# A change to a kernel

A Trainium2 kernel in raw Bass. Each change is traced through the code before it is run; then its result is given, and at the end why.

## The inputs

From the reference program:

~~~python
kernel_name = 'mk_vit_tower_postln_d1_tok_img256_r4_991035'
~~~

The reference program's inputs, by name, type and shape:

~~~text
x: float32 [16, 3, 128, 128]
L0_tok_conv_w: float32 [64, 3, 16, 16]
L0_tok_conv_b: float32 [64]
L0_tok_ln_w: float32 [64]
L0_tok_ln_b: float32 [64]
L0_tok_qkv_w: float32 [192, 64]
L0_tok_qkv_b: float32 [192]
L0_tok_proj_w: float32 [64, 64]
L0_tok_proj_b: float32 [64]
L0_tok_ff_w1: float32 [256, 64]
L0_tok_ff_b1: float32 [256]
L0_tok_ff_w2: float32 [64, 256]
L0_tok_ff_b2: float32 [64]
L0_attn_Wq: float32 [64, 64]
L0_attn_bq: float32 [64]
L0_attn_Wk: float32 [64, 64]
L0_attn_bk: float32 [64]
L0_attn_Wv: float32 [64, 64]
L0_attn_bv: float32 [64]
L0_attn_beta: float32 [2]
L0_ffn_ln1_w: float32 [64]
L0_ffn_ln2_w: float32 [64]
L0_ffn_wq: float32 [64, 64]
L0_ffn_wk: float32 [32, 64]
L0_ffn_wv: float32 [32, 64]
L0_ffn_wo: float32 [64, 64]
L0_ffn_router_w: float32 [8, 64]
L0_ffn_w1: float32 [8, 170, 64]
L0_ffn_w2: float32 [8, 64, 170]
L0_ffn_w3: float32 [8, 170, 64]
~~~

## The kernel

This version passes the check below. Parts that the changes do not touch are left out, as marked.

~~~python
import math
from contextlib import ExitStack
import concourse.bass as bass
from concourse import mybir
ALU = mybir.AluOpType
ACT = mybir.ActivationFunctionType
AX = mybir.AxisListType.X
F32 = mybir.dt.float32
F32R = mybir.dt.float32r
BF16 = mybir.dt.bfloat16
P = 128
B, C, IMG, PATCH = 16, 3, 128, 16
GRID = IMG // PATCH
N = GRID * GRID
D = 64
HALF = 64
COLS = B * N * D // P
HC = COLS // 2
KCH = C * PATCH * PATCH // P
W8 = B // 2
HEADS, HD = 8, 8
SLOTS = HEADS // 2
FF = 256
FH, FHD, FKV = 4, 16, 2
NE, HID = 8, 170
REST = HID - P
PER_REST = P // REST
RESTS = -(-NE // PER_REST)
CH = RESTS + NE
UPBUF = 3
def experts_of(chunk):
    if chunk < RESTS:
        return range(chunk * PER_REST, min((chunk + 1) * PER_REST, NE))
    return range(chunk - RESTS, chunk - RESTS + 1)
DOWN_AT = [D * n for n in range(CH + 1)]
EPS = 1e-5
EPS_RMS = 1e-6
XW = 2 * COLS + D
PAIR = 4 * HC
PACK_A = dict(ident=P, conv_b=1, centring=P, pos=N, ln_w=1, ln_b=1, ln2=1)
PACK_B = dict(ff1=FF, ff1_b=2, ff2=2 * D, ff2_b=1, wq=P, wk=P, wv=P, proj=P, bq=2, bk=1, bv=1, bp=1,
              slot_mask=SLOTS, group_mask=2)
PACK_C = dict(aq=P, ak=P, av=P, abq=1, abk=1, abv=D, beta=2, cosines=2 * N,
              fq=P, fq_turned=P, fk=P, fk_turned=P, fv=2 * FKV * FHD, fo=P, router=NE, rope_cos=N, rope_sin=N,
              causal=2 * N, fhead_mask=FH // 2, rank=NE, ln1=1, pick=2 * NE, pick_rest=2 * RESTS * PER_REST)
PACK_D = dict(up=2 * CH * P)
PACK_E = dict(down=DOWN_AT[CH])
def width(pack):
    return sum(pack.values())
def columns(pack, name):
    at = 0
    for key, n in pack.items():
        if key == name:
            return slice(at, at + n)
        at += n
    raise KeyError(name)
def build(nc, x0, x1, pack_a, pack_b, pack_c, pack_d, pack_e, out):
    with ExitStack() as ctx:
        def sb(name, shape, dt=F32):
            return ctx.enter_context(nc.sbuf_tensor(name, shape, dt))
        made = {}
        def sem(name):
            if name not in made:
                made[name] = ctx.enter_context(nc.semaphore(name))
            return made[name]
        idle_bf = sb("idle_bf", [P, 512], BF16)
        PS = ctx.enter_context(nc.psum_tensor("PS", [P, 8, 512], F32))
        A = sb("pack_a_sb", [P, width(PACK_A)])
        Bp = sb("pack_b_sb", [P, width(PACK_B)])
# ... lines 70 to 74 left out
        def a(name):
            return A[:, columns(PACK_A, name)]
        def b(name):
            return Bp[:, columns(PACK_B, name)]
        def c(name):
            return Cp[:, columns(PACK_C, name)]
# ... lines 81 to 85 left out
        kf = sb("kf", [P, COLS])
# ... lines 87 to 99 left out
        proj_bias = sb("proj_bias", [P, 1])
        h0 = sb("h0", [P, COLS])
        hidden = shared_f[:, :].rearrange("q (m s c) -> q m s c", m=2, s=2)
        f1 = sb("f1", [P, COLS])
# ... lines 104 to 107 left out
        q_groups = sb("q_groups", [P, W8, 2, N])
# ... lines 109 to 114 left out
        bias = sb("bias", [P, N])
# ... lines 116 to 161 left out
        CONSTS = (1.0, EPS, EPS_RMS, EPS_RMS * EPS, -1.0)
        def const(value):
            n = CONSTS.index(value)
            return consts[:, n:n + 1]
        def tiles(t):
            return t[:, :].rearrange("q (t d) -> q t d", d=D)
        def half(t, g):
            return t[:, g * HC:(g + 1) * HC]
        def vo_part(h2, p, g):
            return vo[HALF * h2:HALF * h2 + HALF, p, 4 * g:4 * g + 4, :, h2, 0:HD]
        def vo3_part(h2, p, g):
            return vo3[HALF * h2:HALF * h2 + HALF, p, 4 * g:4 * g + 4, :, h2, 0:FHD]
        SCORE_BANKS = (6, 2)
        TURNED_BANKS = ((1, 4), (3, 7))
        UP_BANKS = ((2, 6), (1, 3), (0, 5))
        DOWN_BANKS = (4, 7, 1, 3, 4, 7, 1, 3)
        REST_SPREAD_BANKS = (1, 3, 2, 6, 2, 6)
        LOGITS_BANK = 4
        ROUTED_BANK = 7
        SPREAD_BANKS = (0, 5, 0, 5, 2, 6, 2, 6)
        FINAL_BANKS = (0, 5)
        REST_BANKS = (4, 7)
        HIGH_AFTER = 1
        PARTS_AT = 5
        ROUTE_AT = 6
        ROUTE_TURN = 2 * CH - 2
        CENTRED_BANKS = (6, 7)
        QKV_BANKS = ((0, 1, 4), (6, 7, 5))
        FFN1_BANKS = (6, 1)
        block = ctx.enter_context(nc.Block())
        @block.sync
        def _(sp):
            for n in range(KCH // 2):
                sp.dma_start(x0_sb[:, n, :], x0[n]).then_inc(sem(f"x_loaded0_{n}"), 16)
            sp.dma_start(A[:, :], pack_a).then_inc(sem("pack_a_loaded"), 16)
            sp.dma_start(Bp[:, :], pack_b).then_inc(sem("pack_b_loaded"), 16)
            for n in range(KCH // 2):
                sp.dma_start(x1_sb[:, n, :], x1[n]).then_inc(sem(f"x_loaded1_{n}"), 16)
            sp.dma_start(up_w[:, :], pack_d).then_inc(sem("up_w_loaded"), 16)
            sp.dma_start(Cp[:, :], pack_c).then_inc(sem("pack_c_loaded"), 16)
            sp.dma_start(down_w[:, :], pack_e).then_inc(sem("down_w_loaded"), 16)
            rows = out.rearrange("(s u p) n d -> s (p n) u d", s=2, p=2)
            for g in range(2):
                sp.wait_ge(sem("out_normed"), g + 1)
                sp.dma_start(rows[0][:, 2 * g:2 * g + 2], tiles(out_sb).rearrange("q (u s) d -> q u s d", s=2)[:, 2 * g:2 * g + 2, 0])\
                    .then_inc(sem("stored"), 16)
            sp.wait_ge(sem("stored"), 64)
        @block.tensor
        def _(pe):
            mm, tp = nc.tensor.matmul, nc.tensor.transpose
            ident = a("ident")
            def stay_awake(n, bank, cols=512):
                for _ in range(n):
                    mm(PS[:, bank, 0:cols], idle_bf[:, 0:P], idle_bf[:, 0:cols], start=True, stop=True)
            def conv_products(g, n):
                pe.wait_ge(sem(f"x_loaded{g}_{n}"), 16)
                piece = x1_sb if g else x0_sb
                for k in range(2):
                    for s in range(2):
                        m = mm(PS[HALF * s:HALF * s + HALF, 4 + g, 0:HC], x0_sb[:, n, PAIR + k * D:PAIR + (k + 1) * D],
                               piece[:, n, (2 * k + s) * HC:(2 * k + s + 1) * HC],
                               start=(n == 0 and k == 0), stop=(n == KCH // 2 - 1 and k == 1))
                if n == KCH // 2 - 1:
                    m.then_inc(sem(f"conv_summed{g}"), 1)
            def centre_embedding(g):
                pe.wait_ge(sem(f"emb_ready{g}"), 1)
                for u in (2 * g, 2 * g + 1):
                    t = mm(PS[:, CENTRED_BANKS[g], (u % 2) * P:(u % 2 + 1) * P], emb[:, u * P:(u + 1) * P], a("centring"),
                           start=True, stop=True)
                t.then_inc(sem("emb_centred"), 1)
            def turn_embedding(g):
                pe.wait_ge(sem("ln0_normed"), g + 1)
                for u in (2 * g, 2 * g + 1):
                    t = tp(PS[:, 4 + g, (u % 2) * P:(u % 2 + 1) * P], normed[:, u * P:(u + 1) * P], ident)
                t.then_inc(sem("emb_turned"), 1)
            def ffn_up(name, src, u_banks, g):
                pe.wait_ge(sem(name + "_in"), g + 1)
                for m in range(2):
                    for s in range(2):
                        r = slice(HALF * s, HALF * s + HALF)
                        t = mm(PS[:, u_banks[g] + s, m * HC:(m + 1) * HC], b("ff1")[r, m * P:(m + 1) * P],
                               src[r, g * HC:(g + 1) * HC], start=True, stop=True)
                t.then_inc(sem(name + "_up"), 1)
            def ffn_down(name, g, bank):
                for m in range(2):
                    pe.wait_ge(sem(name + "_gelu"), 2 * g + m + 1)
                    for s in range(2):
                        r = slice(HALF * s, HALF * s + HALF)
                        t = mm(PS[r, bank, 0:HC], b("ff2")[:, m * D:(m + 1) * D],
                               hidden[:, m, s, g * HC:(g + 1) * HC], start=(m == 0), stop=(m == 1))
                t.then_inc(sem(name + "_down"), 1)
            def values(src, w, wide, bank, g):
                for u in (2 * g, 2 * g + 1):
                    at = (u % 2) * 2 * wide
                    t = mm(PS[:, bank, at:at + 2 * wide], src[:, u * P:(u + 1) * P], w, start=True, stop=True)
                return t
            def queries_keys_values1(g):
                q_bank, k_bank, v_bank = QKV_BANKS[g]
                pe.wait_ge(sem(f"f1_ready{g}"), 1)
                mm(PS[:, q_bank, 0:HC], b("wq"), half(f1, g), start=True, stop=True).then_inc(sem("q1_mm"), 1)
                mm(PS[:, k_bank, 0:HC], b("wk"), half(f1, g), start=True, stop=True).then_inc(sem("k1_mm"), 1)
                values(f1, b("wv"), D, v_bank, g).then_inc(sem("v1_mm"), 1)
            def scores1(w):
                if w % 4 == 0:
                    pe.wait_ge(sem("q1_act"), w // 4 + 1)
                    pe.wait_ge(sem("k1_act"), w // 4 + 1)
                    pe.wait_ge(sem("k1_dve"), 3 * (w // 4 + 1))
                if w >= 2:
                    pe.wait_ge(sem("att1_shifted"), w - 1)
                if w == 2:
                    pe.wait_ge(sem("q1_act"), 2)
                    pe.wait_ge(sem("kf_ready"), 2)
                for s in range(2):
                    r = slice(HALF * s, HALF * s + HALF)
                    t = mm(PS[:, SCORE_BANKS[w % 2] + s, 0:HC], q_groups[r, w].rearrange("q h n -> q (h n)"),
                           k_slots[r, w].rearrange("q h n -> q (h n)"), start=True, stop=True)
                t.then_inc(sem("att1_scores"), 1)
            def turn1(w):
                pe.wait_ge(sem("att1_shifted"), w + 1)
                if w >= 2:
                    pe.wait_ge(sem("att1_probs"), w - 1)
                for ch in range(4):
                    t = tp(PS[:, w % 2, ch * P:(ch + 1) * P], shifted[:, w % 2, ch * P:(ch + 1) * P], ident)
                t.then_inc(sem("att1_turned"), 1)
            def mix1(w):
                if w % 4 == 0:
                    pe.wait_ge(sem("v1_act"), w // 4 + 1)
                    pe.wait_ge(sem("v1_dve"), w // 4 + 1)
                pe.wait_ge(sem("att1_probs"), w + 1)
                wide = 2 * (HD + 1)
                for s in range(2):
                    r = slice(HALF * s, HALF * s + HALF)
                    for ch in range(4):
                        at = ((w % 4) * 4 + ch) * wide
                        col = (2 * s + ch % 2) * P + (ch // 2) * HALF
                        t = mm(PS[r, 4 + w // 4, at:at + wide], probs[:, w % 2, col:col + HALF],
                               vo[:, w % 2, (w // 2) * 2 + s, ch].rearrange("q e d -> q (e d)"), start=True, stop=True)
                t.then_inc(sem("att1_mixed"), 1)
            def mixed_to_features(name, bank, g):
                pe.wait_ge(sem(name + "_divided"), g + 1)
                for w in range(4 * g, 4 * g + 4):
                    for s in range(2):
                        r = slice(HALF * s, HALF * s + HALF)
                        t = mm(PS[r, bank, (w % 4) * N:(w % 4 + 1) * N], on[r, w, :], ident[r, r], start=True, stop=True)
                t.then_inc(sem(name + "_back"), 1)
            def project1(g):
                pe.wait_ge(sem("att1_ready"), g + 1)
                mm(PS[:, 2 + g, 0:HC], b("proj"), half(attended, g),
                   start=True, stop=True).then_inc(sem("proj_mm"), 1)
            pe.wait_ge(sem("idle_made"), 1)
            stay_awake(7, 3)
            conv_products(0, 0)
            stay_awake(1, 3)
            conv_products(0, 1)
            stay_awake(1, 3)
            conv_products(0, 2)
            stay_awake(2, 3, 256)
            pe.wait_ge(sem("pack_a_loaded"), 16)
            centre_embedding(0)
            stay_awake(1, 3)
            conv_products(1, 0)
            pe.wait_ge(sem("pack_b_loaded"), 16)
            mm(PS[:, 2, 0:1], b("proj"), b("bv"), start=True, stop=True).then_inc(sem("proj_bv"), 1)
            stay_awake(1, 3)
            conv_products(1, 1)
            turn_embedding(0)
            stay_awake(1, 3)
            conv_products(1, 2)
            ffn_up("ffn1", h0, (0, 2), 0)
            stay_awake(1, 3)
            centre_embedding(1)
            ffn_down("ffn1", 0, FFN1_BANKS[0])
            stay_awake(2, 3, 256)
            queries_keys_values1(0)
            stay_awake(1, 3)
            turn_embedding(1)
            stay_awake(1, 3)
            pe.wait_ge(sem("proj_bias_made"), 1)
            ffn_up("ffn1", h0, (0, 2), 1)
            pe.wait_ge(sem("vo_set"), 3)
            scores1(0)
            stay_awake(1, 1)
            ffn_down("ffn1", 1, FFN1_BANKS[1])
            scores1(1)
            turn1(0)
            queries_keys_values1(1)
            turn1(1)
            mix1(0)
            scores1(2)
            for w in range(3, W8):
                scores1(w)
                turn1(w - 1)
                mix1(w - 2)
            stay_awake(2, 6)
            turn1(W8 - 1)
            mix1(W8 - 2)
            mixed_to_features("att1", 0, 0)
            mix1(W8 - 1)
            project1(0)
            mixed_to_features("att1", 1, 1)
            stay_awake(1, 7)
            project1(1)
            ffn_up("ffn2", h2, (4, 0), 0)
            ffn_up("ffn2", h2, (4, 0), 1)
            for g in range(2):
                ffn_down("ffn2", g, 6 + g)
            def turn2(g):
                pe.wait_ge(sem("att2_shifted"), g + 1)
                for u in (2 * g, 2 * g + 1):
                    t = tp(PS[:, 4 * g + 1, (u % 2) * P:(u % 2 + 1) * P], s2_shift[:, u * P:(u + 1) * P], ident)
                t.then_inc(sem("att2_turned"), 1)
# ... lines 373 to 392 left out
            for g in range(2):
                values(h3, c("av"), D, 4 * g + 2, g).then_inc(sem("v2_mm"), 1)
            turn2(1)
            for g in range(2):
# ... lines 397 to 425 left out
            def scores3(g, hg):
                mm(PS[:, 4 * g + hg, :], ident_bf[:, :], causal_bf[:, :], start=True, stop=True, skip_group_check=True)
                pe.wait_ge(sem("q3_ready"), g + 1)
                pe.wait_ge(sem("k3_ready"), g + 1)
                for w in range(4 * g, 4 * g + 4):
                    for s in range(2):
                        rows = slice(HALF * s + 32 * hg, HALF * s + 32 * hg + 32)
                        t = mm(PS[HALF * s:HALF * s + HALF, 4 * g + hg, (w % 4) * P:(w % 4 + 1) * P],
                               q3[rows, w * N:(w + 1) * N], k3_heads[rows, w].rearrange("q h n -> q (h n)"),
                               start=False, stop=True, skip_group_check=True)
                t.then_inc(sem("att3_scores"), 1)
            def turn3(i):
                if i >= 2:
                    pe.wait_ge(sem("att3_probs"), i - 1)
                pe.wait_ge(sem("att3_shifted"), i + 1)
                for n in range(4):
                    t = tp(PS[:, 2 + 4 * (i % 2), n * P:(n + 1) * P], shifted[:, i % 2, n * P:(n + 1) * P], ident)
                t.then_inc(sem("att3_turned"), 1)
# ... lines 444 to 457 left out
            def open3(g):
                mm(PS[:, 4 * g, 0:HC], ident, half(h4, g), start=True, stop=True, skip_group_check=True)
            pe.wait_ge(sem("masks_made"), 2)
            def values3(g):
                values(h4f, c("fv"), FKV * FHD, 3 + 4 * g, g).then_inc(sem("v3_mm"), 1)
            def output3(g):
                pe.wait_ge(sem("att3_ready"), g + 1)
                for u in (2 * g, 2 * g + 1):
                    t = mm(PS[:, 4 * g, (u % 2) * P:(u % 2 + 1) * P], attended3[:, u * P:(u + 1) * P], c("fo"),
                           start=False, stop=True, skip_group_check=True)
                t.then_inc(sem("fo_mm"), 1)
            def parts_to_features(g):
                pe.wait_ge(sem("parts_ready"), g + 1)
                for s in range(2):
                    for u in (2 * g, 2 * g + 1):
                        t = tp(PS[:, TURNED_BANKS[s][g], (u % 2) * P:(u % 2 + 1) * P], parts[:, 2 * u + s].rearrange("q l d -> q (l d)"), ident)
                t.then_inc(sem("parts_turned"), 1)
# ... lines 475 to 496 left out
            def router_products():
                pe.wait_ge(sem("router_made"), 3)
                for t8 in range(8):
                    u, s = t8 // 2, t8 % 2
                    t = mm(PS[:, LOGITS_BANK, t8 * 2 * NE:(t8 + 1) * 2 * NE], xf[:, u // 2, s, (u % 2) * P:(u % 2 + 1) * P],
                           router_parts[:, :, :].rearrange("q l e -> q (l e)"), start=True, stop=True)
                t.then_inc(sem("logits_mm"), 1)
            def routes_to_rows():
                pe.wait_ge(sem("route_split"), 1)
                for u in range(4):
                    t = mm(PS[:, ROUTED_BANK, u * P:(u + 1) * P],
                           route_parts[:, u].rearrange("q c l k -> q (c l k)"), ident,
                           start=True, stop=True)
                t.then_inc(sem("routes_turned"), 1)
            def half_ready(g):
                pe.wait_ge(sem("xf_ready0"), g + 1)
                pe.wait_ge(sem("xf_ready1"), g + 1)
            pe.wait_ge(sem("up_split"), 2)
            half_ready(0)
            for n in range(2 * CH):
# ... lines 517 to 530 left out
                for v in range(2):
                    at = (2 * ch + v) * P
                    up = PS[:, UP_BANKS[n % UPBUF][v], :]
                    mm(up, up_hi[:, at:at + P], moving, start=True, stop=False)
                    mm(up, up_lo[:, at:at + P], moving, start=False, stop=True).then_inc(sem("up_mm"), 1)
            def expert_down(e, bank, tok):
                pe.wait_ge(sem("hh_ready"), CH + RESTS + e + 1)
                ch = RESTS + e
                for s in range(2):
                    t = mm(PS[HALF * s:HALF * s + HALF, bank, tok], down_w[:, DOWN_AT[ch]:DOWN_AT[ch] + D], hh[:, ch, s, tok],
                           start=True, stop=True)
                t.then_inc(sem("down_mm"), 1)
            def rests_down(g):
                pe.wait_ge(sem("expert_weighted"), 5 + g)
                tok = slice(g * HC, (g + 1) * HC)
                for ch in range(RESTS):
                    for s in range(2):
                        t = mm(PS[HALF * s:HALF * s + HALF, REST_BANKS[g], tok], down_w[:, DOWN_AT[ch]:DOWN_AT[ch] + D], hh[:, ch, s, tok],
                               start=(ch == 0), stop=(ch == RESTS - 1))
                t.then_inc(sem("rest_mm"), 1)
            def spread_routes(e):
                rows = slice(4 * NE * (e % 4), 4 * NE * (e % 4 + 1))
                mm(PS[:, SPREAD_BANKS[e], :], pick[rows, e, :], route_rows[rows, :], start=True, stop=True)\
                    .then_inc(sem("routes_spread"), 1)
            def spread_rests(t, group):
                rows = slice(4 * NE * group, 4 * NE * (group + 1))
                mm(PS[0:PER_REST * REST, REST_SPREAD_BANKS[t], :], pick_rest[rows, t, :], route_rows[rows, :], start=True, stop=True)\
                    .then_inc(sem("rests_spread"), 1)
            def open_final(g):
                pe.wait_ge(sem("h45_centred"), g + 1)
                mm(PS[:, FINAL_BANKS[g], 0:HC], ident, half(h45, g), start=True, stop=True, skip_group_check=True)
            def turn_into_final(src, g):
                for u in (2 * g, 2 * g + 1):
                    t = mm(PS[:, FINAL_BANKS[g], (u % 2) * P:(u % 2 + 1) * P], src[:, u * P:(u + 1) * P], ident,
                           start=False, stop=True, skip_group_check=True)
                return t
# ... lines 567 to 615 left out
        def _(act):
            f = nc.scalar.activation
            def bring_table(func):
                f(table_use[:, :], const(1.0), func)
            def roots(name, dst, factor, eps):
                for g in range(2):
                    act.wait_ge(sem(name + "_sq_sum"), g + 1)
                    f(dst[:, 4 * g:4 * g + 4], sq_sums[:, 4 * g:4 * g + 4], ACT.Sqrt, scale=factor, bias=const(eps))\
                        .then_inc(sem(name + "_std"), 1)
            def squares_of(name, ready, count, src):
                for g in range(2):
                    act.wait_ge(sem(ready), count[g])
                    f(half(squares, g), half(src, g), ACT.Square).then_inc(sem(name + "_squared"), 1)
            def gelus(name, u_banks, g):
                act.wait_ge(sem(name + "_up"), g + 1)
                for m in range(2):
                    f(hidden[:, m, :, g * HC:(g + 1) * HC],
                      PS[:, u_banks[g]:u_banks[g] + 2, m * HC:(m + 1) * HC],
                      ACT.Gelu_apprx_tanh, bias=b("ff1_b")[:, m:m + 1]).then_inc(sem(name + "_gelu"), 1)
            act.wait_ge(sem("consts_made"), 1)
            bring_table(ACT.Sqrt)
            def squares0(g):
                act.wait_ge(sem("emb_centred"), g + 1)
                f(half(squares, g), PS[:, CENTRED_BANKS[g], 0:HC], ACT.Square).then_inc(sem("ln0_squared"), 1)
            act.wait_ge(sem("pack_a_loaded"), 16)
            act.wait_ge(sem("conv_summed0"), 1)
            f(half(emb, 0), PS[:, 4, 0:HC], ACT.Identity, bias=a("conv_b")).then_inc(sem("emb_ready0"), 1)
            squares0(0)
            act.wait_ge(sem("ln0_sq_sum"), 1)
            f(std[:, 0:4], sq_sums[:, 0:4], ACT.Sqrt, scale=1.0 / D, bias=const(EPS)).then_inc(sem("ln0_std"), 1)
            bring_table(ACT.Gelu_apprx_tanh)
            act.wait_ge(sem("pack_b_loaded"), 16)
            gelus("ffn1", (0, 2), 0)
            squares0(1)
            act.wait_ge(sem("ffn1_down"), 1)
            f(half(f1, 0), PS[:, FFN1_BANKS[0], 0:HC], ACT.Identity, bias=b("ff2_b")).then_inc(sem("f1_ready0"), 1)
            def queries1(g):
                act.wait_ge(sem("q1_mm"), g + 1)
                for h in range(2):
                    t = f(q_groups[:, 4 * g:4 * g + 4, h, :], PS[:, QKV_BANKS[g][0], 0:HC].rearrange("q (w n) -> q w n", n=N), ACT.Identity,
                          scale=b("group_mask")[:, h:h + 1], bias=b("bq")[:, h:h + 1])
                t.then_inc(sem("q1_act"), 1)
            def last_slot1(g):
                act.wait_ge(sem("kf_ready"), g + 1)
                f(k_slots[:, 4 * g:4 * g + 4, SLOTS - 1, :], half(kf, g).rearrange("q (w n) -> q w n", n=N), ACT.Copy,
                  scale=b("slot_mask")[:, SLOTS - 1:SLOTS]).then_inc(sem("k1_act"), 1)
            def values1(g):
                act.wait_ge(sem("v1_mm"), g + 1)
                src = PS[HALF:P, 4 + g, 0:HC].rearrange("q (t c e d) -> q t c e d", t=4, c=4, e=2)
                for h2_ in range(2):
                    t = f(vo_part(h2_, 1, g), src[:, :, :, h2_, :], ACT.Copy)
                t.then_inc(sem("v1_act"), 1)
            queries1(0)
            last_slot1(0)
            act.wait_ge(sem("vo_set"), 3)
            values1(0)
            gelus("ffn1", (0, 2), 1)
            bring_table(ACT.Exp)
            scale1 = float(HD) ** -0.5
            for w in range(W8):
                act.wait_ge(sem("att1_turned"), w + 1)
                if w >= 2:
                    act.wait_ge(sem("att1_mixed"), w - 1)
                f(probs[:, w % 2, :], PS[:, w % 2, :], ACT.Exp, scale=scale1).then_inc(sem("att1_probs"), 1)
                if w == 0:
# ... lines 681 to 683 left out
                if w == 2:
                    values1(1)
            for g in range(2):
                act.wait_ge(sem("att1_back"), g + 1)
# ... lines 688 to 718 left out
            def values3(g):
                act.wait_ge(sem("v3_mm"), g + 1)
                for h2_ in range(2):
                    for p in range(2):
                        src = PS[HALF * p:HALF * (p + 1), 3 + 4 * g, 0:P].rearrange(
                            "q (t c d) -> q t c d", t=4, c=FKV)
                        t = f(vo3_part(h2_, p, g), src, ACT.Copy)
                t.then_inc(sem("v3_ready"), 1)
            def probabilities3(i):
                act.wait_ge(sem("att3_turned"), i + 1)
                if i >= 2:
                    act.wait_ge(sem("att3_mixed"), i - 1)
                f(probs[:, i % 2, :], PS[:, 2 + 4 * (i % 2), :], ACT.Exp, scale=scale3).then_inc(sem("att3_probs"), 1)
            def attended_copy3(g):
                act.wait_ge(sem("att3_back"), g + 1)
                f(half(attended3, g), PS[:, 3 + 4 * g, 0:HC], ACT.Copy).then_inc(sem("att3_ready"), 1)
            def squares3(g):
                act.wait_ge(sem("fo_mm"), g + 1)
                f(half(squares, g), PS[:, 4 * g, 0:HC], ACT.Square, scale=float(D) ** -0.5).then_inc(sem("rms2_squared"), 1)
            def high_part(g):
                act.wait_ge(sem("rms2_normed"), g + 1)
                f(parts[:, 4 * g:4 * g + 4, 0, :].bitcast(F32R), tiles(h5n)[:, 4 * g:4 * g + 4], ACT.Copy)\
                    .then_inc(sem("high_ready"), 1)
            def turned_copy(g):
                act.wait_ge(sem("parts_turned"), g + 1)
                f(xf[:, g, 1, :], PS[:, TURNED_BANKS[1][g], 0:HC], ACT.Copy).then_inc(sem("xf_ready1"), 1)
# ... lines 745 to 794 left out
        def _(pool):
# ... lines 796 to 812 left out
            pool.wait_ge(sem("ln0_sq_sum"), 2)
            g_.tensor_scalar(std[:, 4:8], sq_sums[:, 4:8], 1.0 / D, EPS, ALU.mult, ALU.add).then_inc(sem("ln0_above"), 1)
            pool.wait_ge(sem("ln0_above"), 1)
            g_.tensor_tensor(rstd[:, 4:8], std[:, 4:8], minus_half[:, 4:8], ALU.pow).then_inc(sem("ln0_rstd"), 1)
            pool.wait_ge(sem("pack_a_loaded"), 16)
            pool.wait_ge(sem("pack_c_loaded"), 16)
            g_.tensor_scalar(router_s[:, :], c("router"), a("ln2"), None, ALU.mult).then_inc(sem("router_made"), 1)
            pool.wait_ge(sem("router_made"), 1)
            g_.tensor_copy(router_parts[:, 0], router_s[:, :]).then_inc(sem("router_made"), 1)
# ... lines 822 to 827 left out
            for g in range(2):
                pool.wait_ge(sem("rope_q"), g + 1)
                g_.tensor_tensor(half(q3, g), half(rope[:, 2], g), half(rope[:, 3], g), ALU.add).then_inc(sem("q3_ready"), 1)
            for g in range(2):
                at = slice(4 * g, 4 * g + 4)
                pool.wait_ge(sem("rms2_sq_sum"), g + 1)
                g_.tensor_scalar(std_rms[:, at], sq_sums[:, at], EPS_RMS, None, ALU.add).then_inc(sem("rms2_above"), 1)
                pool.wait_ge(sem("rms2_above"), g + 1)
                g_.tensor_tensor(rstd_rms[:, at], std_rms[:, at], minus_half[:, at], ALU.pow).then_inc(sem("rms2_rstd"), 1)
            g_.tensor_copy(pick_rest[:, :, :].rearrange("k t (n j) -> k (t n) j", n=PER_REST),
                           c("pick_rest").unsqueeze(2).to_broadcast([P, 2 * RESTS * PER_REST, REST]))
# ... lines 839 to 841 left out
            def pair(dst, x0, x1, op):
                return g_.tensor_tensor(small[dst][:, :, :], small[x0][:, :, :], x1, op)
            def spread(name):
                return few[name][:, :].unsqueeze(2).to_broadcast([P, 8, NE])
# ... lines 846 to 868 left out
        def _(ve):
            v = nc.vector
            def block_sums(name, w, n):
                v.reduce_sum(means[:, 0:n], w.rearrange("q (n d) -> q n d", d=D), AX).then_inc(sem(name + "_sum"), 1)
            def less_means(name, w, n):
                blocks = w.rearrange("q (n d) -> q n d", d=D)
                ve.wait_ge(sem(name + "_sum"), 1)
                return v.scalar_tensor_tensor(out=blocks, in0=means[:, 0:n].unsqueeze(2).to_broadcast([P, n, D]),
                                              scalar=-1.0 / D, in1=blocks, op0=ALU.mult, op1=ALU.add)
            def centre(name, w, n):
                block_sums(name, w, n)
                return less_means(name, w, n)
            def sum_squares(name, g):
                ve.wait_ge(sem(name + "_squared"), g + 1)
                v.reduce_sum(sq_sums[:, 4 * g:4 * g + 4], tiles(squares)[:, 4 * g:4 * g + 4], AX)\
                    .then_inc(sem(name + "_sq_sum"), 1)
            def invert(name, g, dst, src):
                ts = slice(4 * g, 4 * g + 4)
                ve.wait_ge(sem(name + "_std"), g + 1)
                v.reciprocal(dst[:, ts], src[:, ts]).then_inc(sem(name + "_rstd"), 1)
            def scale(name, g, dst, src, by):
                ts = slice(4 * g, 4 * g + 4)
                ve.wait_ge(sem(name + "_rstd"), g + 1)
                return v.tensor_tensor(tiles(dst)[:, ts], tiles(src)[:, ts], by[:, ts].unsqueeze(2).to_broadcast([P, 4, D]),
                                       ALU.mult)
            def normalised0(g):
                ts = slice(4 * g, 4 * g + 4)
                ve.wait_ge(sem("ln0_rstd"), g + 1)
                v.tensor_tensor(tiles(normed)[:, ts], PS[:, CENTRED_BANKS[g], 0:HC].rearrange("q (t d) -> q t d", d=D),
                                rstd[:, ts].unsqueeze(2).to_broadcast([P, 4, D]), ALU.mult).then_inc(sem("ln0_normed"), 1)
            def place0(g):
                ve.wait_ge(sem("emb_turned"), g + 1)
                v.scalar_tensor_tensor(out=half(h0, g).rearrange("q (w n) -> q w n", n=N),
                                       in0=PS[:, 4 + g, 0:HC].rearrange("q (w n) -> q w n", n=N), scalar=a("ln_w"),
                                       in1=pos_b[:, :].unsqueeze(1).to_broadcast([P, W8 // 2, N]),
                                       op0=ALU.mult, op1=ALU.add).then_inc(sem("ffn1_in"), 1)
            def centre_values2():
                centre("av", c("av"), 2).then_inc(sem("v2_centred"), 1)
                ve.wait_ge(sem("v2_centred"), 1)
                centre("abv", c("abv"), 1).then_inc(sem("v2_centred"), 1)
            def make_bias():
                v.tensor_scalar(q2_bias[:, :], c("abq"), float(D) ** -0.5, None, ALU.mult)
                v.tensor_scalar(bias[:, :], c("cosines")[:, N:2 * N], c("beta")[:, 1:2], None, ALU.mult)\
                    .then_inc(sem("bias_made"), 1)
                ve.wait_ge(sem("bias_made"), 1)
                v.scalar_tensor_tensor(out=bias[:, :], in0=c("cosines")[:, 0:N], scalar=c("beta")[:, 0:1], in1=bias[:, :],
                                       op0=ALU.mult, op1=ALU.add).then_inc(sem("bias_made"), 1)
            def keys1(g):
                ve.wait_ge(sem("k1_mm"), g + 1)
                v.tensor_scalar(half(kf, g), PS[:, QKV_BANKS[g][1], 0:HC], b("bk"), None, ALU.add).then_inc(sem("kf_ready"), 1)
            def first_slots1(g, slots):
                ve.wait_ge(sem("kf_ready"), g + 1)
                for h in slots:
                    t = v.tensor_scalar(k_slots[:, 4 * g:4 * g + 4, h, :], half(kf, g).rearrange("q (w n) -> q w n", n=N),
                                        b("slot_mask")[:, h:h + 1], None, ALU.mult)
                t.then_inc(sem("k1_dve"), len(slots))
            def values1(g):
                ve.wait_ge(sem("v1_mm"), g + 1)
                src = PS[0:HALF, 4 + g, 0:HC].rearrange("q (t c e d) -> q t c e d", t=4, c=4, e=2)
                for h2_ in range(2):
                    t = v.tensor_copy(vo_part(h2_, 0, g), src[:, :, :, h2_, :])
                t.then_inc(sem("v1_dve"), 1)
            def shift(name, rows, n):
                ve.wait_ge(sem(name + "_scores"), n + 1)
                if n >= 2:
                    ve.wait_ge(sem(name + "_turned"), n - 1)
                tops = top[:, n % 2, :].rearrange("q (b h) -> q b h", b=2)
                v.reduce_max(tops, rows, AX).then_inc(sem(name + "_top"), 1)
                ve.wait_ge(sem(name + "_top"), n + 1)
                v.tensor_tensor(shifted[:, n % 2, :].rearrange("q (b h n) -> q b h n", b=2, n=N), rows,
                                tops.unsqueeze(3).to_broadcast([P, 2, 4, N]), ALU.subtract)\
                    .then_inc(sem(name + "_shifted"), 1)
            def divide(name, bank, g, heads, size):
                ve.wait_ge(sem(name + "_mixed"), (4 if name == "att1" else 2) * (g + 1))
                mix = PS[:, bank, 0:4 * heads * (size + 1)].rearrange("q (w h d) -> q w h d", w=4, h=heads)
                rec = r1[:, 4 * g:4 * g + 4, 0:heads]
                v.reciprocal(rec, mix[:, :, :, size]).then_inc(sem(name + "_recip"), 1)
                ve.wait_ge(sem(name + "_recip"), g + 1)
                v.tensor_tensor(on[:, 4 * g:4 * g + 4, :].rearrange("q w (h d) -> q w h d", h=heads), mix[:, :, :, 0:size],
                                rec.unsqueeze(3).to_broadcast([P, 4, heads, size]), ALU.mult)\
                    .then_inc(sem(name + "_divided"), 1)
            ve.wait_ge(sem("pack_a_loaded"), 16)
            v.tensor_scalar(pos_b[:, :], a("pos"), a("ln_b"), None, ALU.add).then_inc(sem("pos_b_made"), 1)
            sum_squares("ln0", 0)
            ve.wait_ge(sem("pack_b_loaded"), 16)
            ve.wait_ge(sem("proj_bv"), 1)
            v.tensor_tensor(proj_bias[:, :], PS[:, 2, 0:1], b("bp"), ALU.add).then_inc(sem("proj_bias_made"), 1)
            invert("ln0", 0, rstd, std)
            normalised0(0)
            ve.wait_ge(sem("pos_b_made"), 1)
            place0(0)
            ve.wait_ge(sem("conv_summed1"), 1)
            v.tensor_scalar(half(emb, 1), PS[:, 5, 0:HC], a("conv_b"), None, ALU.add).then_inc(sem("emb_ready1"), 1)
            sum_squares("ln0", 1)
            normalised0(1)
            keys1(0)
            place0(1)
            first_slots1(0, range(3))
            for w in range(W8):
                bank = SCORE_BANKS[w % 2]
                shift("att1", PS[:, bank:bank + 2, 0:HC].rearrange("q b (h n) -> q b h n", n=N), w)
                if w == 0:
                    ve.wait_ge(sem("vo_set"), 3)
                    values1(0)
                    ve.wait_ge(sem("ffn1_down"), 2)
                    v.tensor_scalar(half(f1, 1), PS[:, FFN1_BANKS[1], 0:HC], b("ff2_b"), None, ALU.add).then_inc(sem("f1_ready1"), 1)
                if w == 1:
                    keys1(1)
                    first_slots1(1, range(1))
                if w == 2:
                    first_slots1(1, range(1, 3))
                if w == 3:
                    values1(1)
                if w == 4:
                    ve.wait_ge(sem("pack_c_loaded"), 16)
                    centre_values2()
                if w == 5:
# ... lines 986 to 988 left out
            ve.wait_ge(sem("up_w_loaded"), 16)
            v.tensor_scalar(up_hi[:, :], up_w[:, :], a("ln2"), None, ALU.mult).then_inc(sem("up_high"), 1)
            divide("att1", 5, 1, HEADS, HD)
            ve.wait_ge(sem("proj_bias_made"), 1)
            ve.wait_ge(sem("up_high"), 1)
            for g in range(2):
                ve.wait_ge(sem("proj_mm"), g + 1)
                v.scalar_tensor_tensor(out=half(h2, g), in0=PS[:, 2 + g, 0:HC], scalar=proj_bias[:, 0:1],
                                       in1=half(h0, g), op0=ALU.add, op1=ALU.add).then_inc(sem("ffn2_in"), 1)
                up = slice(g * CH * P, (g + 1) * CH * P)
                v.scalar_tensor_tensor(out=up_lo[:, up], in0=up_w[:, up], scalar=a("ln2"), in1=up_hi[:, up].bitcast(F32),
# ... lines 1000 to 1003 left out
            for g in range(2):
                ve.wait_ge(sem("ffn2_down"), g + 1)
                v.scalar_tensor_tensor(out=half(h3, g), in0=PS[:, 6 + g, 0:HC], scalar=b("ff2_b"),
                                       in1=half(h2, g), op0=ALU.add, op1=ALU.add).then_inc(sem("h3_ready"), 1)
            for g in range(2):
                ve.wait_ge(sem("k2_mm"), g + 1)
                v.tensor_scalar(half(k2, g), PS[:, 4 * g + 1, 0:HC], c("abk"), None, ALU.add).then_inc(sem("k2_dve"), 1)
            for g in range(2):
                ts = slice(4 * g, 4 * g + 4)
# ... lines 1013 to 1018 left out
            for g in range(2):
                ve.wait_ge(sem("v2_mm"), g + 1)
                v.tensor_tensor(v2[:, 4 * g:4 * g + 4, 0:D], PS[:, 4 * g + 2, 0:HC].rearrange("q (t d) -> q t d", d=D),
                                c("abv").unsqueeze(1).to_broadcast([P, 4, D]), ALU.add).then_inc(sem("v2_ready"), 1)
            less_means("down", down_w[:, :], DOWN_AT[CH] // D).then_inc(sem("down_centred"), 1)
            for g in range(2):
# ... lines 1025 to 1033 left out
            for g in range(2):
                ve.wait_ge(sem("h3_turned"), g + 1)
                ve.wait_ge(sem("o2_ready"), g + 1)
                v.tensor_tensor(half(sum2, g), PS[:, 4 * g + 3, 0:HC], half(o2, g), ALU.add).then_inc(sem("ln1_in"), 1)
            for g in range(2):
                sum_squares("ln1", g)
# ... lines 1040 to 1048 left out
            for g in range(2):
                cols = slice(g * HC, (g + 1) * HC)
                for n in range(4):
# ... lines 1052 to 1056 left out
                    if n == 1:
                        t.then_inc(sem("rope_k"), 1)
                        ve.wait_ge(sem("rope_k"), g + 1)
                        v.tensor_tensor(half(kr, g), rope[:, 0, cols], rope[:, 1, cols], ALU.add).then_inc(sem("kr_ready"), 1)
                t.then_inc(sem("rope_q"), 1)
            def shift3(i):
                g, hg = i // 2, i % 2
                shift("att3", PS[:, 4 * g + hg, :].rearrange("q (b h n) -> q b h n", b=2, n=N), i)
            def normalised(g):
                ts = slice(4 * g, 4 * g + 4)
                ve.wait_ge(sem("rms2_rstd"), g + 1)
                v.tensor_tensor(tiles(h5n)[:, ts], PS[:, 4 * g, 0:HC].rearrange("q (t d) -> q t d", d=D),
                                rstd_rms[:, ts].unsqueeze(2).to_broadcast([P, 4, D]), ALU.mult).then_inc(sem("rms2_normed"), 1)
            def low_part(g):
                ts = slice(4 * g, 4 * g + 4)
                ve.wait_ge(sem("high_ready"), g + 1)
                v.tensor_tensor(parts[:, ts, 1, :], tiles(h5n)[:, ts], parts[:, ts, 0, :], ALU.subtract)\
                    .then_inc(sem("parts_ready"), 1)
            def turned_copy(g):
                ve.wait_ge(sem("parts_turned"), g + 1)
                v.tensor_copy(xf[:, g, 0, :], PS[:, TURNED_BANKS[0][g], 0:HC]).then_inc(sem("xf_ready0"), 1)
            def residual(g):
                v.tensor_tensor(half(h45, g), PS[:, 4 * g, 0:HC], half(h4, g), ALU.add).then_inc(sem("h45_ready"), 1)
            shift3(0)
            shift3(1)
# ... lines 1082 to 1091 left out
            def spread(name):
                return few[name][:, :].unsqueeze(2).to_broadcast([P, 8, NE])
# ... lines 1094 to 1098 left out
            def top_of(dst, src):
                return v.reduce_max(few[dst][:, :], small[src][:, :, :], AX)
            def sum_of(dst, src):
                return v.reduce_sum(few[dst][:, :], small[src][:, :, :], AX)
            for n in range(2 * CH):
# ... lines 1104 to 1152 left out
                if n == ROUTE_AT + 10:
                    ve.wait_ge(routed, 11)
                    v.scalar_tensor_tensor(out=few["total_eps"][:, :], in0=few["sum"][:, :], scalar=1e-9, in1=few["total"][:, :],
                                           op0=ALU.mult, op1=ALU.add).then_inc(routed, 1)
                    ve.wait_ge(routed, 12)
                    v.reciprocal(few["rtotal"][:, :], few["total_eps"][:, :]).then_inc(routed, 1)
# ... lines 1159 to 1162 left out
                if n in (ROUTE_AT + 13, ROUTE_AT + 14):
# ... lines 1164 to 1166 left out
                    v.scalar_tensor_tensor(out=tiles(h45)[:, ts], in0=means[:, ts].unsqueeze(2).to_broadcast([P, 4, D]),
                                           scalar=-1.0 / D, in1=tiles(h45)[:, ts], op0=ALU.mult, op1=ALU.add).then_inc(sem("h45_centred"), 1)
            def weight_rest(t):
                used = REST * len(experts_of(t // 2))
                ve.wait_ge(sem("rests_spread"), t + 1)
                v.tensor_tensor(hh[0:used, t // 2, t % 2, :], PS[0:used, REST_SPREAD_BANKS[t], :], hh[0:used, t // 2, t % 2, :], ALU.mult)\
                    .then_inc(sem("rest_weighted"), 1)
# ... lines 1174 to 1207 left out
def layouts(np, t):
    def w(name):
        return np.asarray(t[name])
    def both(m):
        return np.concatenate([m, m], axis=0)
    def diag(m):
        n = m.shape[1]
        z = np.zeros((P, 2 * n), np.float32)
        z[:D, :n] = m
        z[D:, n:] = m
        return z
    def col(vec):
        return both(vec.reshape(D, 1))
    def row(vec):
        return np.broadcast_to(vec.reshape(1, -1), (P, vec.size))
    def pack(names, parts):
        assert {k: v.shape[1] for k, v in parts.items()} == names, \
            {k: v.shape for k, v in parts.items() if v.shape[1] != names.get(k)}
        return np.ascontiguousarray(np.concatenate([parts[k] for k in names], axis=1))
# ... lines 1227 to 1239 left out
    pack_b = pack(PACK_B, dict(
        ff1=both(w("L0_tok_ff_w1").T), ff1_b=w("L0_tok_ff_b1").reshape(2, P).T,
        ff2=w("L0_tok_ff_w2").T.reshape(2, P, D).transpose(1, 0, 2).reshape(P, 2 * D), ff2_b=col(w("L0_tok_ff_b2")),
        wq=diag(qkv[0:D].T), wk=diag(qkv[D:2 * D].T), wv=diag(qkv[2 * D:].T), proj=diag(w("L0_tok_proj_w").T),
        bq=np.where(feature // HD // SLOTS == np.arange(2)[None, :], col(qkv_b[0:D]), np.float32(0)), bk=col(qkv_b[D:2 * D]), bv=col(qkv_b[2 * D:]), bp=col(w("L0_tok_proj_b")),
        slot_mask=(feature // HD % SLOTS == np.arange(SLOTS)[None, :]).astype(np.float32),
# ... lines 1246 to 1256 left out
    wq = w("L0_ffn_wq").reshape(FH, FHD, D)
    wk = w("L0_ffn_wk").reshape(FKV, FHD, D)[[h // (FH // FKV) for h in range(FH)]]
    spread_row, rest_col = np.arange(P)[:, None], np.arange(2 * RESTS * PER_REST)[None, :]
    causal = np.where(n[:, None] >= n[None, :], 0.0, -1e30).astype(np.float32)
    pack_c = pack(PACK_C, dict(
# ... lines 1262 to 1267 left out
        rope_cos=both(np.tile(cos, (FH, 1))), rope_sin=both(np.tile(sign * sin, (FH, 1))),
        causal=both(np.tile(causal, (1, 2))),
# ... lines 1270 to 1287 left out
def kernel(**inputs):
# ... lines 1289 to 1293 left out
    for name, arr in layouts(np, inputs).items():
        arrays[name + "_dram"] = arr
        args.append(nc.dram_tensor(name + "_dram", arr.shape, mybir.dt.from_np(arr.dtype), kind="ExternalInput").ap())
    args.append(nc.dram_tensor("out_dram", (B, N, D), F32, kind="ExternalOutput").ap())
# ... lines 1298 to 1301 left out
~~~

## The check

Each version is built for the chip and then run in the instruction-level simulator with its race detector on. The run must end, and the outputs must be finite and agree with the reference within bounds. A version can fail by a data race, a semaphore race, a deadlock, NaN or inf, wrong values, a read of memory that it has not written, or a refusal by the build. The simulator fills memory that was never written with NaN and refuses most reads of bytes that still belong to an earlier tile.

## Change 1, to the kernel above

~~~diff
--- before.py
+++ after.py
@@ -186,7 +186,7 @@
         ROUTE_AT = 6
         ROUTE_TURN = 2 * CH - 2
         CENTRED_BANKS = (6, 7)
-        QKV_BANKS = ((0, 1, 4), (6, 7, 5))
+        QKV_AT = (((0, 0), (1, 0), (4, 0)), ((1, 0), (5, HC), (5, 0)))
         FFN1_BANKS = (6, 1)
         block = ctx.enter_context(nc.Block())
         @block.sync
@@ -194,9 +194,9 @@
             for n in range(KCH // 2):
                 sp.dma_start(x0_sb[:, n, :], x0[n]).then_inc(sem(f"x_loaded0_{n}"), 16)
             sp.dma_start(A[:, :], pack_a).then_inc(sem("pack_a_loaded"), 16)
-            sp.dma_start(Bp[:, :], pack_b).then_inc(sem("pack_b_loaded"), 16)
             for n in range(KCH // 2):
                 sp.dma_start(x1_sb[:, n, :], x1[n]).then_inc(sem(f"x_loaded1_{n}"), 16)
+            sp.dma_start(Bp[:, :], pack_b).then_inc(sem("pack_b_loaded"), 16)
             sp.dma_start(up_w[:, :], pack_d).then_inc(sem("up_w_loaded"), 16)
             sp.dma_start(Cp[:, :], pack_c).then_inc(sem("pack_c_loaded"), 16)
             sp.dma_start(down_w[:, :], pack_e).then_inc(sem("down_w_loaded"), 16)
@@ -255,12 +255,13 @@
                     at = (u % 2) * 2 * wide
                     t = mm(PS[:, bank, at:at + 2 * wide], src[:, u * P:(u + 1) * P], w, start=True, stop=True)
                 return t
-            def queries_keys_values1(g):
-                q_bank, k_bank, v_bank = QKV_BANKS[g]
+            def queries_keys1(g):
+                (q_bank, q_at), (k_bank, k_at), _ = QKV_AT[g]
                 pe.wait_ge(sem(f"f1_ready{g}"), 1)
-                mm(PS[:, q_bank, 0:HC], b("wq"), half(f1, g), start=True, stop=True).then_inc(sem("q1_mm"), 1)
-                mm(PS[:, k_bank, 0:HC], b("wk"), half(f1, g), start=True, stop=True).then_inc(sem("k1_mm"), 1)
-                values(f1, b("wv"), D, v_bank, g).then_inc(sem("v1_mm"), 1)
+                mm(PS[:, q_bank, q_at:q_at + HC], b("wq"), half(f1, g), start=True, stop=True).then_inc(sem("q1_mm"), 1)
+                mm(PS[:, k_bank, k_at:k_at + HC], b("wk"), half(f1, g), start=True, stop=True).then_inc(sem("k1_mm"), 1)
+            def values1(g):
+                values(f1, b("wv"), D, 4 + g, g).then_inc(sem("v1_mm"), 1)
             def scores1(w):
                 if w % 4 == 0:
                     pe.wait_ge(sem("q1_act"), w // 4 + 1)
@@ -268,9 +269,6 @@
                     pe.wait_ge(sem("k1_dve"), 3 * (w // 4 + 1))
                 if w >= 2:
                     pe.wait_ge(sem("att1_shifted"), w - 1)
-                if w == 2:
-                    pe.wait_ge(sem("q1_act"), 2)
-                    pe.wait_ge(sem("kf_ready"), 2)
                 for s in range(2):
                     r = slice(HALF * s, HALF * s + HALF)
                     t = mm(PS[:, SCORE_BANKS[w % 2] + s, 0:HC], q_groups[r, w].rearrange("q h n -> q (h n)"),
@@ -278,6 +276,8 @@
                 t.then_inc(sem("att1_scores"), 1)
             def turn1(w):
                 pe.wait_ge(sem("att1_shifted"), w + 1)
+                if w == 1:
+                    pe.wait_ge(sem("q1_act"), 2)
                 if w >= 2:
                     pe.wait_ge(sem("att1_probs"), w - 1)
                 for ch in range(4):
@@ -318,41 +318,36 @@
             stay_awake(2, 3, 256)
             pe.wait_ge(sem("pack_a_loaded"), 16)
             centre_embedding(0)
-            stay_awake(1, 3)
             conv_products(1, 0)
+            conv_products(1, 1)
+            turn_embedding(0)
+            conv_products(1, 2)
             pe.wait_ge(sem("pack_b_loaded"), 16)
             mm(PS[:, 2, 0:1], b("proj"), b("bv"), start=True, stop=True).then_inc(sem("proj_bv"), 1)
+            ffn_up("ffn1", h0, (0, 2), 0)
+            centre_embedding(1)
+            stay_awake(1, 3, 256)
+            ffn_down("ffn1", 0, FFN1_BANKS[0])
             stay_awake(1, 3)
-            conv_products(1, 1)
-            turn_embedding(0)
-            stay_awake(1, 3)
-            conv_products(1, 2)
-            ffn_up("ffn1", h0, (0, 2), 0)
-            stay_awake(1, 3)
-            centre_embedding(1)
-            ffn_down("ffn1", 0, FFN1_BANKS[0])
-            stay_awake(2, 3, 256)
-            queries_keys_values1(0)
-            stay_awake(1, 3)
+            queries_keys1(0)
             turn_embedding(1)
-            stay_awake(1, 3)
+            values1(0)
             pe.wait_ge(sem("proj_bias_made"), 1)
             ffn_up("ffn1", h0, (0, 2), 1)
             pe.wait_ge(sem("vo_set"), 3)
             scores1(0)
-            stay_awake(1, 1)
             ffn_down("ffn1", 1, FFN1_BANKS[1])
             scores1(1)
             turn1(0)
-            queries_keys_values1(1)
+            scores1(2)
+            queries_keys1(1)
+            values1(1)
+            mix1(0)
             turn1(1)
-            mix1(0)
-            scores1(2)
             for w in range(3, W8):
                 scores1(w)
                 turn1(w - 1)
                 mix1(w - 2)
-            stay_awake(2, 6)
             turn1(W8 - 1)
             mix1(W8 - 2)
             mixed_to_features("att1", 0, 0)
@@ -626,9 +621,11 @@
                 for g in range(2):
                     act.wait_ge(sem(ready), count[g])
                     f(half(squares, g), half(src, g), ACT.Square).then_inc(sem(name + "_squared"), 1)
-            def gelus(name, u_banks, g):
+            def gelus(name, u_banks, g, between=None):
                 act.wait_ge(sem(name + "_up"), g + 1)
                 for m in range(2):
+                    if m == 1 and between:
+                        between()
                     f(hidden[:, m, :, g * HC:(g + 1) * HC],
                       PS[:, u_banks[g]:u_banks[g] + 2, m * HC:(m + 1) * HC],
                       ACT.Gelu_apprx_tanh, bias=b("ff1_b")[:, m:m + 1]).then_inc(sem(name + "_gelu"), 1)
@@ -645,14 +642,13 @@
             f(std[:, 0:4], sq_sums[:, 0:4], ACT.Sqrt, scale=1.0 / D, bias=const(EPS)).then_inc(sem("ln0_std"), 1)
             bring_table(ACT.Gelu_apprx_tanh)
             act.wait_ge(sem("pack_b_loaded"), 16)
-            gelus("ffn1", (0, 2), 0)
-            squares0(1)
+            gelus("ffn1", (0, 2), 0, lambda: squares0(1))
             act.wait_ge(sem("ffn1_down"), 1)
             f(half(f1, 0), PS[:, FFN1_BANKS[0], 0:HC], ACT.Identity, bias=b("ff2_b")).then_inc(sem("f1_ready0"), 1)
             def queries1(g):
                 act.wait_ge(sem("q1_mm"), g + 1)
                 for h in range(2):
-                    t = f(q_groups[:, 4 * g:4 * g + 4, h, :], PS[:, QKV_BANKS[g][0], 0:HC].rearrange("q (w n) -> q w n", n=N), ACT.Identity,
+                    t = f(q_groups[:, 4 * g:4 * g + 4, h, :], PS[:, QKV_AT[g][0][0], 0:HC].rearrange("q (w n) -> q w n", n=N), ACT.Identity,
                           scale=b("group_mask")[:, h:h + 1], bias=b("bq")[:, h:h + 1])
                 t.then_inc(sem("q1_act"), 1)
             def last_slot1(g):
@@ -671,6 +667,8 @@
             values1(0)
             gelus("ffn1", (0, 2), 1)
             bring_table(ACT.Exp)
+            act.wait_ge(sem("ffn1_down"), 2)
+            f(half(f1, 1), PS[:, FFN1_BANKS[1], 0:HC], ACT.Identity, bias=b("ff2_b")).then_inc(sem("f1_ready1"), 1)
             scale1 = float(HD) ** -0.5
             for w in range(W8):
                 act.wait_ge(sem("att1_turned"), w + 1)
@@ -915,7 +913,10 @@
                                        op0=ALU.mult, op1=ALU.add).then_inc(sem("bias_made"), 1)
             def keys1(g):
                 ve.wait_ge(sem("k1_mm"), g + 1)
-                v.tensor_scalar(half(kf, g), PS[:, QKV_BANKS[g][1], 0:HC], b("bk"), None, ALU.add).then_inc(sem("kf_ready"), 1)
+                bank, at = QKV_AT[g][1]
+                if g == 1:
+                    ve.wait_ge(sem("v1_mm"), 2)
+                v.tensor_scalar(half(kf, g), PS[:, bank, at:at + HC], b("bk"), None, ALU.add).then_inc(sem("kf_ready"), 1)
             def first_slots1(g, slots):
                 ve.wait_ge(sem("kf_ready"), g + 1)
                 for h in slots:
@@ -950,9 +951,6 @@
             ve.wait_ge(sem("pack_a_loaded"), 16)
             v.tensor_scalar(pos_b[:, :], a("pos"), a("ln_b"), None, ALU.add).then_inc(sem("pos_b_made"), 1)
             sum_squares("ln0", 0)
-            ve.wait_ge(sem("pack_b_loaded"), 16)
-            ve.wait_ge(sem("proj_bv"), 1)
-            v.tensor_tensor(proj_bias[:, :], PS[:, 2, 0:1], b("bp"), ALU.add).then_inc(sem("proj_bias_made"), 1)
             invert("ln0", 0, rstd, std)
             normalised0(0)
             ve.wait_ge(sem("pos_b_made"), 1)
@@ -960,6 +958,9 @@
             ve.wait_ge(sem("conv_summed1"), 1)
             v.tensor_scalar(half(emb, 1), PS[:, 5, 0:HC], a("conv_b"), None, ALU.add).then_inc(sem("emb_ready1"), 1)
             sum_squares("ln0", 1)
+            ve.wait_ge(sem("pack_b_loaded"), 16)
+            ve.wait_ge(sem("proj_bv"), 1)
+            v.tensor_tensor(proj_bias[:, :], PS[:, 2, 0:1], b("bp"), ALU.add).then_inc(sem("proj_bias_made"), 1)
             normalised0(1)
             keys1(0)
             place0(1)
@@ -970,13 +971,9 @@
                 if w == 0:
                     ve.wait_ge(sem("vo_set"), 3)
                     values1(0)
-                    ve.wait_ge(sem("ffn1_down"), 2)
-                    v.tensor_scalar(half(f1, 1), PS[:, FFN1_BANKS[1], 0:HC], b("ff2_b"), None, ALU.add).then_inc(sem("f1_ready1"), 1)
-                if w == 1:
+                if w == 2:
                     keys1(1)
-                    first_slots1(1, range(1))
-                if w == 2:
-                    first_slots1(1, range(1, 3))
+                    first_slots1(1, range(3))
                 if w == 3:
                     values1(1)
                 if w == 4:
~~~

### Trace

1. Hunks in order.
 - `QKV_AT` replaces `QKV_BANKS`. Group 1 moves: q to bank 1 at 0, k to bank 5 at HC, v to bank 5 at 0.
 - The `pack_b` load moves behind the `x1` loads.
 - PE: `queries_keys1` and `values1` are split. `scores1` loses its w == 2 waits. `turn1(1)` gains `q1_act` >= 2.
 - PE schedule: fewer `stay_awake` calls, `proj_bv` later, `scores1(2)` before `queries_keys1(1)`, and `mix1(0)` before `turn1(1)`.
 - ACT: `gelus` takes `between`, `squares0(1)` runs between the two gelus, and `f1` half 1 moves from DVE to ACT.
 - DVE: `keys1(1)` reads bank 5 at HC after `v1_mm` >= 2. `proj_bias` is later. `keys1(1)` and all three slots run at w == 2.

2. Sizes. COLS = 16*64*64/128 = 512 and HC = 256. Bank 5 holds v in columns 0:256 and k in 256:512, exactly 512 fp32. No operand leaves its bank.

3. Pack B. PE waits for it before `proj_bv`, ACT before `gelus`, and DVE before `proj_bias`, which precedes `keys1(0)`. The DVE work moved ahead of that wait (`invert`, `normalised0(0)`, `place0(0)`, `emb` half 1) reads `a(...)` and its own buffers only. Part of pool is left out, so its own waits are not visible.

4. Does the embedding part still progress? `place0(0)` gives `ffn1_in` 1, and PE runs `ffn_up` group 0 into banks 0 and 1. DVE gives `emb_ready1` after `conv_summed1`, and PE runs `centre_embedding(1)`. ACT does gelu m=0, then `squares0(1)` waits for `emb_centred` 2, which PE issues before it waits for any gelu in `ffn_down`. DVE `sum_squares("ln0", 1)` gets `ln0_squared` 2, then `proj_bv` is already met, then pool gives `ln0_rstd` 2. PE `turn_embedding(1)` needs `ln0_normed` 2, which DVE gives before `keys1(0)`. `keys1(0)` needs only `k1_mm` 1, issued before `turn_embedding(1)`. There is no cycle.

5. Banks in that part.
 - Bank 2 column 0 is read by `proj_bias`. `ffn_up` group 1, the next writer of bank 2, waits for `proj_bias_made`. The idle matmuls use bank 3.
 - Bank 6: `ffn_down` group 0 overwrites the centred values. `normalised0(0)` precedes `place0(0)`, whose `ffn1_in` PE has waited for, and `squares0(0)` precedes it through the statistics.
 - Bank 7: ACT squares and DVE `normalised0(1)` are ordered through `ln0_squared`.
 - Banks 0 and 1: q and k of group 0 follow `f1_ready0`, which ACT issues after both gelus.
 - Bank 4: `values1(0)` follows `place0(0)`, covered by `ffn1_in` 1.
 - Bank 5: `turn_embedding(1)` follows the DVE read for `emb` half 1, covered by `ln0_normed` 2.

6. `ffn_down` group 1 writes bank 1. DVE `keys1(0)` read it, and `scores1(0)` has waited for `k1_dve` 3, which follows. `scores1(0)` in banks 6 and 7 follows `f1_ready0` and `ln0_normed` 2. `scores1(1)` in banks 2 and 3 follows `ffn1_gelu` 4.

7. `f1` half 1 on ACT. It waits for `ffn1_down` 2, which needs gelus 3 and 4, earlier on ACT, and `scores1(0)`, which needs `q1_act` 1, `k1_act` 1 and `k1_dve` 3, all issued earlier on their queues. It reads bank 1 while PE may write banks 2, 3, 0, 6 and 7, so there is no shared bank. `f1_ready1` has a single incrementer.

8. Do the removed w == 2 waits matter? They protected banks 6 and 7 when q and k of group 1 lay there. Now `scores1(2)` overwrites only scores 0, and `att1_shifted` >= 1 covers those reads. It reads slots and groups at w = 2, made in group 0.

9. Group 1 products. `queries_keys1(1)` waits for `f1_ready1`, so ACT has read bank 1 before q lands there. Bank 5 was last read by `place0(1)`, and `ffn_up` group 1 waited for `ffn1_in` 2. k is complete before v's `start=True`. The Trainium skill's PSUM page says such a matmul clears bits over the bank, not data, so k in 256:512 survives, and nothing accumulates onto it later.

10. Is bank 5 shared at one time by PE and DVE? `keys1(1)` waits for `v1_mm` 2, so PE has finished both writes. ACT `values1(1)` also reads bank 5, partitions 64:128, while `keys1(1)` reads all 128: can they meet? ACT's call stands after `probs(2)`, which orders it only behind `shift` 2 by `att1_turned` 3. The remaining order must come through `last_slot1(1)`, which waits for `kf_ready` 2. Its call is in lines 681 to 683, left out. The printed remainder of the loop has no other call, and `scores1(4)` needs `k1_act` 2 while the loop is running. Those lines stand ahead of `if w == 2:`. For a call at w 0 or 1, the ACT read follows `kf_ready` 2. The printed lines do not fix w.

11. `mix1(4)` writes bank 5 after `v1_act` 2 and `v1_dve` 2. DVE `values1(1)` at w == 3 follows `keys1(1)`. DVE reads partitions 0:64 and ACT 64:128, which are different quadrants.

12. `turn1(1)` fills bank 1 and waits for `q1_act` 2. ACT must issue `queries1(1)` before `probs(1)`, which waits for `att1_turned` 2. Line 681 is the body of `if w == 0:`, in the right place for it, though unprinted. Its supply, `q1_mm` 2, comes before `turn1(1)` on PE. `mix1(0)` needs `att1_probs` 1, from ACT before those lines.

13. Can ACT, held on `kf_ready` 2, block its own supply? DVE w=1 needs `scores1(1)`. DVE w=2 needs `att1_scores` 3 and `att1_turned` 1, both issued by PE before `queries_keys1(1)`. `keys1(1)` then needs `k1_mm` 2 and `v1_mm` 2, which PE issues after `f1_ready1`, before the ACT loop. There is no cycle even with `last_slot1(1)` at w == 0.

14. Counts. `k1_dve` is 3, then 3 more from `range(3)`, so 6 as `scores1(4)` asks. PE runs `turn1(1)`, `scores1(3)`, `turn1(2)`, `mix1(1)`, then `scores1(4)`. DVE reaches 6 after shift 2, without needing `scores1(4)`.

15. Tail. Removing `stay_awake(2, 6)` takes no wait away. `mixed_to_features` into banks 0 and 1 follows the `att1_probs` waits in `mix1(6)` and `mix1(7)`.

16. No failure follows from the printed lines. The riskiest access is the bank 5 read by `keys1(1)`, closed against PE by `ve.wait_ge(sem("v1_mm"), 2)` and against ACT by `act.wait_ge(sem("kf_ready"), g + 1)` if the unprinted call comes early. The version is expected to pass, with residual doubt on lines 681 to 683.

Verdict before the run: it passes the check (chance of passing: 85 in 100).

### Result

The version passed the check.

## Why change 1 passed

A near version failed with a data race:

~~~text
PsumBankConflict: PSUM bank conflict (core 0): DVE READ(PS) and the earlier PE WRITE(PS) both use PSUM bank 5, partitions 0-31, and nothing orders them: the earlier instruction is PE instruction #80 and engine DVE is only synchronized with PE instructions through #78.
Prior Instruction I-177 :  PE Matmult out=[dt.float32@PS_set+2688:[[4096, 128], [1, 128]]] in=[dt.float32@pack_b_sb_set+643:[[910, 128], [1, 128]], dt.float32@f1_set+384:[[512, 128], [1, 128]]] start_tensor_calc=True stop_tensor_calc=True tile_size=(128, 128) tile_position=(0, 0)  update:S[v1_mm]++1
[cut]
~~~

From that version to this one:

~~~diff
--- before.py
+++ after.py
@@ -915,4 +915,6 @@
                 ve.wait_ge(sem("k1_mm"), g + 1)
                 bank, at = QKV_AT[g][1]
+                if g == 1:
+                    ve.wait_ge(sem("v1_mm"), 2)
                 v.tensor_scalar(half(kf, g), PS[:, bank, at:at + HC], b("bk"), None, ALU.add).then_inc(sem("kf_ready"), 1)
             def first_slots1(g, slots):
~~~

The change puts group 1's keys and values in one bank: `QKV_AT` gives k bank 5 at HC and v bank 5 at 0. `queries_keys1(1)` raises `k1_mm` to 2, and `values1(1)` on PE then writes bank 5 twice more. A DVE read that has waited only for `k1_mm` could overlap those writes, although the columns are disjoint.

The line that keeps this right is `ve.wait_ge(sem("v1_mm"), 2)`. It stands before the `tensor_scalar` that reads the keys, and only PE's second value product raises `v1_mm` to 2.

The near version lacked it. The message names PE #80, at PS+2688. That is bank 5, column 128, with f1+384 as input, so it is the u = 3 product that updates `v1_mm`. DVE was synchronized only through #78, the key product, two instructions earlier.

The deciding rule is that two engines may not use one PSUM bank and quadrant unordered. The message enforces it, and the PSUM page of the Trainium skill states it: disjoint columns still collide. Before the change k was in bank 7 and v in bank 5, so waiting for `k1_mm` was enough. The near version was not run on a chip; by that page an overlap raises `PSUM_COLLISION` and can give the reader wrong data.

The trace in hindsight. The forecast was right. Step 10 decided it: `keys1(1)` waits for `v1_mm` 2, so PE's key product and both value products in bank 5 are over. Step 9 supplied the other half, that v's `start=True` leaves k's data in place.

Step 3 is false where it says the moved DVE work reads "`a(...)` and its own buffers only". It also reads PS banks 6, 4 and 5, which PE wrote, and `std`, which ACT wrote. Step 1 is false where it lists v among the moves of group 1: `QKV_BANKS` already had v in bank 5 from column 0, and only q and k moved.

Steps 10, 12 and 13 rested partly on left-out lines 681 to 683, and step 3 on unseen pool waits. The pass settles for the simulator that the new order does not deadlock. The printed message concerns a read against a write, so whether the check also reports two reads of one bank, such as ACT's bank 5 read and `keys1(1)`, is not shown here. It does not show where `last_slot1(1)` is called.

To carry over. When a change packs two PE products into one PSUM bank and quadrant, check that every reader on another engine waits for the last of the two, not only for the one whose columns it reads, unless PE waits for that reader before it writes the later one.
